# A change to a kernel

A Trainium2 kernel in raw Bass. Each change is traced through the code before it is run; then its result is given, and at the end why.

## The inputs

From the reference program:

~~~python
kernel_name = 'mk_adaln_d1_jaxref_r8_9ac680'
_drawn_inputs = setup_inputs
def setup_inputs(seed: int=0):
    np.random.seed(seed)
    _w = jnp.asarray
    def _L0_attn_setup():
        import jax, jax.numpy as jnp
        import numpy as np
        B, S, D = (1, 512, 128)
        H, W = (16, 64)
        HD = D // H
        key = jax.random.key(seed)
        k1, k2, k3 = jax.random.split(key, 3)
        x = jax.random.normal(k1, (B, S, D), dtype=jnp.float32)
        w_qkv = jax.random.normal(k2, (D, 3 * D), dtype=jnp.float32) * 0.02
        w_out = jax.random.normal(k3, (D, D), dtype=jnp.float32) * 0.02
        return {'x': x, 'w_qkv': w_qkv, 'w_out': w_out}
    _L0_attn_in = _L0_attn_setup()
    def _L0_ffn_setup():
        import jax, jax.numpy as jnp
        import numpy as np
        DIM = 128
        HID = 352
        E = 8
        TOPK = 2
        B, S = (4, 128)
        key = jax.random.key(seed)
        k_x, k_g, k1, k2, k3 = jax.random.split(key, 5)
        scale_d = 1.0 / np.sqrt(DIM)
        scale_h = 1.0 / np.sqrt(HID)
        return {'x': jax.random.normal(k_x, (B, S, DIM), dtype=jnp.float32), 'Wg': jax.random.normal(k_g, (E, DIM), dtype=jnp.float32) * scale_d, 'W1': jax.random.normal(k1, (E, HID, DIM), dtype=jnp.float32) * scale_d, 'W3': jax.random.normal(k3, (E, HID, DIM), dtype=jnp.float32) * scale_d, 'W2': jax.random.normal(k2, (E, DIM, HID), dtype=jnp.float32) * scale_h}
    _L0_ffn_in = _L0_ffn_setup()
    _L0_c = _w((lambda *s: np.random.randn(*s).astype(np.float32) * 0.05)(8, 128))
    _L0_wmod = _w((lambda *s: np.random.randn(*s).astype(np.float32) * 0.05)(128, 6 * 128) * 128 ** (-0.5))
    _d = {'L0_attn_x': _L0_attn_in['x'], 'L0_attn_w_qkv': _L0_attn_in['w_qkv'], 'L0_attn_w_out': _L0_attn_in['w_out'], 'L0_ffn_Wg': _L0_ffn_in['Wg'], 'L0_ffn_W1': _L0_ffn_in['W1'], 'L0_ffn_W3': _L0_ffn_in['W3'], 'L0_ffn_W2': _L0_ffn_in['W2'], 'L0_c': _L0_c, 'L0_wmod': _L0_wmod}
    _x0 = _d['L0_attn_x']
    _d['L0_attn_x'] = jax.random.normal(jax.random.fold_in(jax.random.key(seed), 1), (8, 256, 128), dtype=_x0.dtype)
    del _x0
    return _d
def setup_inputs(seed=0):
    import zlib
    import numpy as np
    out = dict(_drawn_inputs(seed))
    spreads = {}
    factors = {'L0_attn_w_qkv': 8.0, 'L0_attn_w_out': 8.0}
    for name, (base, spread) in spreads.items():
        noise = np.random.default_rng([zlib.crc32(name.encode()), seed]).standard_normal(out[name].shape)
        drawn = base * np.exp(spread * noise) if base else spread * noise
        out[name] = jnp.asarray(drawn.astype(out[name].dtype))
    for name, factor in factors.items():
        out[name] = (out[name] * factor).astype(out[name].dtype)
    return out
~~~

## The kernel

This version passes the check below. Parts that the changes do not touch are left out, as marked.

~~~python
from contextlib import ExitStack
import concourse.bass as bass
from concourse import mybir
F32 = mybir.dt.float32
BF16 = mybir.dt.bfloat16
I32 = mybir.dt.int32
U32 = mybir.dt.uint32
ALU = mybir.AluOpType
ACT = mybir.ActivationFunctionType
AX_X = mybir.AxisListType.X
P = 128
B, S, D = 8, 256, 128
H, W = 16, 64
HD = D // H
E, TOPK, HID = 8, 2, 352
EPS = 1e-5
NT = B * S // P
TOKENS = B * S
REGION = TOKENS + P
N_ROWS = E * REGION + P
N_SLOTS = -(-(TOPK * TOKENS // P + E - 1) // 4) * 4
COUNTED = B - 3
N_EARLY = (COUNTED * TOPK * S - E * (P - 1)) // P
N_MID = ((B - 1) * TOPK * S - E * (P - 1)) // P - N_EARLY
N_FIRST = N_EARLY + N_MID
N_LATE = N_SLOTS - N_FIRST
# ... lines 27 to 30 left out
HIDP = 384
KT = HIDP // P
WE = 2 * HID + KT * D
# ... lines 34 to 41 left out
def _columns(table, names):
    at = 0
    for name, n in names:
        table[name] = (at, at + n)
        at += n
    return at
N_CF = _columns(CF, [("ident", P), ("headmask", H), ("iota8", E), ("base8", E), ("tokid", 2 * NT),
                     ("padrow", PAY), ("half", NT)])
N_CR = _columns(CR, [("steps", E * NT), ("tri8", E * E), ("slot", N_LATE * E), ("region", E), ("fours", N_LATE // 4)])
N_CB = _columns(CB, [("ident", P), ("before", P), ("ones", P), ("region", E), ("late", 4 * W), ("none", 4 * W)])
CB_USED = CB["late"][0] + W
def build(nc, x, c_t, wqkv, wout, wmod, wg_t, we, cf, cr, cb, out):
    routed = nc.dram_tensor("routed", [N_ROWS, PAY], F32, kind="Internal").ap()
    ranked = nc.dram_tensor("ranked", [TOPK * TOKENS, D], F32, kind="Internal").ap()
    mod_rows = nc.dram_tensor("mod_rows", [B, 4 * D], F32, kind="Internal").ap()
    with ExitStack() as ctx:
        def sb(name, shape, dt=F32):
            return ctx.enter_context(nc.sbuf_tensor(name, shape, dt))
        def sem(name):
            return ctx.enter_context(nc.semaphore(name))
        pairs = [ctx.enter_context(nc.psum_tensor(f"pair{i}", [P, 1024], F32)) for i in range(4)]
        bank = [pairs[i // 2][:, (i % 2) * 512:(i % 2) * 512 + 512] for i in range(8)]
        X, Y, Z = pairs[0], pairs[1], pairs[2]
        Z0, Z1, M0, M1 = bank[4], bank[5], bank[6], bank[7]
# ... lines 66 to 72 stand in the diff
        ct_sb = sb("ct_sb", [P, B])
        wqkv_sb = sb("wqkv_sb", [P, 3 * D])
        wout_sb = sb("wout_sb", [P, D])
        wmod_sb = sb("wmod_sb", [P, 6 * D])
        wg_sb = sb("wg_sb", [P, E])
        we_sb = sb("we_sb", [P, E * WE])
        silu_c = sb("silu_c", [P, B])
        warm = sb("warm", [P, 1])
        idle = sb("idle", [P, 512], BF16)
        mod_t = sb("mod_t", [P, 2 * B])
# ... lines 83 to 101 left out
        nd = sb("nd", [P, 4, 4, 32])
# ... lines 103 to 134 left out
        jump = sb("jump", [1, E])
        hop = sb("hop", [1, E])
        ge = sb("ge", [1, N_LATE, E])
        ge_t = sb("ge_t", [1, N_LATE, E])
        slot_e = sb("slot_e", [1, N_LATE])
        slot_t = sb("slot_t", [1, N_LATE])
        fours = sb("fours", [1, 1])
        begun = sb("begun", [1, N_LATE // 4])
        table = sb("table", [1, 2 * N_SLOTS + E + 1], I32)
        xt_in = [sb(f"xt_in{i}", [P, PAY]) for i in range(4)]
# ... lines 145 to 152 stand in the diff
        fin_b = sb("fin_b", [P, NT, D])
        spread = sb("spread", [P, NT, TOPK, P])
        ex = sb("ex", [P, NT])
        exd = sb("exd", [P, NT])
        w_hi = sb("w_hi", [P, NT])
        w_lo = sb("w_lo", [P, NT])
        def cf_(name, rows=P):
            a, z = CF[name]
            return cf_sb[0:rows, a:z]
        def cr_(name):
# ... lines 163 to 167 left out
        ident, ident_b, headmask = cf_("ident"), cb_("ident"), cf_("headmask")
        ones_b = cb_("ones")
        late = cb_sb[:, CB["late"][0]:CB["late"][0] + W]
        nd_high = nd[:, :, :, :].rearrange("p s j i -> p (s j i)").bitcast(BF16).rearrange(
# ... lines 172 to 191 left out
        ld_e = sem("ld_e")
# ... lines 193 to 202 left out
        zeroed = sem("zeroed")
# ... lines 204 to 235 left out
        ont_done = sem("ont_done")
        ont_copied = sem("ont_copied")
        woutg_ready = sem("woutg_ready")
        y_done = sem("y_done")
        x2_ready = sem("x2_ready")
# ... lines 241 to 248 left out
        h2t_copied = sem("h2t_copied")
        gate_done = sem("gate_done")
        sc8_ready = sem("sc8_ready")
# ... lines 252 to 254 left out
        hot_ready = sem("hot_ready")
        hot2_ready = sem("hot2_ready")
        prefix_done = sem("prefix_done")
        junk_ready = sem("junk_ready")
# ... lines 259 to 262 left out
        count_read = sem("count_read")
        table_ready = sem("table_ready")
        ends_ready = sem("ends_ready")
        fours_counted = sem("fours_counted")
        fours_ready = sem("fours_ready")
        padded = [sem(f"padded{i}") for i in range(2)]
        xt_loaded = [sem(f"xt_loaded{i}") for i in range(4)]
        xt_done = sem("xt_done")
        xt_copied = sem("xt_copied")
        ix_ready = sem("ix_ready")
        h1_done = sem("h1_done")
# ... lines 274 to 281 stand in the diff
        fin_in = [sem(f"fin_in{i}") for i in range(PARTS)]
        ex_ready = sem("ex_ready")
        w_ready = sem("w_ready")
        hi_spread = sem("hi_spread")
        lo_spread = sem("lo_spread")
        summed = sem("summed")
        gated_part = [sem(f"gated_part{i}") for i in range(PARTS)]
        part_done = [sem(f"part_done{i}") for i in range(PARTS)]
        fin_out = sem("fin_out")
        block = ctx.enter_context(nc.Block())
        def counter(eng, name):
            r = eng.alloc_register(f"{name}_count")
            eng.reg_mov(r, 0)
            return r
        def finish_part(eng, i):
            part = slice(PART * i, PART * i + PART)
            eng.wait_ge(gated_part[i], 1)
            eng.tensor_tensor(fin_b[:, part, :], fin_b[:, part, :], x_all[:, part, :], ALU.add).then_inc(part_done[i], 1)
        def late_fours(eng):
            eng.wait_ge(fours_ready, 1)
            return eng.value_load(table[0:1, 2 * N_SLOTS + E:2 * N_SLOTS + E + 1],
                                  min_val=(TOPK * TOKENS // P - N_FIRST) // 4, max_val=N_LATE // 4)
        WARM = (7, 3, 2, 3, 22)
        def pad(eng, e, done):
            row = eng.value_load(table[0:1, 2 * N_SLOTS + e:2 * N_SLOTS + e + 1], min_val=0, max_val=N_ROWS - P)
# ... lines 307 to 313 stand in the diff
            aside = aside or (lambda i, at: None)
            for s in range(-2, STRAIGHT):
                if s == STRAIGHT - 1:
                    n = late_fours(eng)
                step(s, s % 4, [c for c, d in STAGES if s + d >= 0], lambda at: aside(s + 2, at))
# ... lines 319 to 326 stand in the diff
            return not isinstance(s, int) or s >= n
        @block.sync
        def _(sp):
            xv = x.rearrange("b (a p) d -> p (b a) d", p=P)
            sp.dma_start(x_all[:, 0:2, :], xv[:, 0:2, :]).then_inc(ld_x0, 16)
            sp.dma_start(x_all[:, 2:4, :], xv[:, 2:4, :]).then_inc(ld_x1, 16)
            sp.dma_start(cf_sb[:, :], cf).then_inc(ld_f, 16)
            sp.dma_start(wmod_sb[:, 2 * D:6 * D], wmod[:, 2 * D:6 * D]).then_inc(ld_m, 16)
            sp.dma_start(cb_sb[:, :], cb[:, 0:CB_USED]).then_inc(ld_b, 16)
            sp.dma_start(x_all[:, 4:NT, :], xv[:, 4:NT, :]).then_inc(ld_x, 16)
# ... lines 337 to 344 left out
            for g in range(G):
# ... lines 346 to 351 left out
                if g < len(WE_PIECES):
                    a, z = WE_PIECES[g]
                    sp.dma_start(we_sb[:, a:z], we[:, a:z]).then_inc(ld_e, 16)
            def load(s, r):
                if after(s, 4):
                    sp.wait_ge(xt_done, s - 3)
                    sp.wait_ge(ix_ready, s - 3)
                row = sp.value_load(table[0:1, bass.ds(s, 1)], min_val=0, max_val=N_ROWS - P)
                sp.dma_start(xt_in[r][:, :], routed[bass.ds(row, P), :]).then_inc(xt_loaded[r], 16)
            sp.wait_ge(table_ready, 1)
            for r in range(2):
                sp.wait_ge(scattered[r], 16 + 64 * ((COUNTED + 1 - r) // 2))
            for s in range(N_EARLY):
                load(s, s % 4)
            sp.wait_ge(table_ready, 2)
# ... lines 367 to 369 left out
            for s in range(N_EARLY, N_FIRST):
                load(s, s % 4)
                if s == N_EARLY:
                    sp.wait_ge(ends_ready, 1)
                if s - N_EARLY < len(sp_pads):
                    pad(sp, sp_pads[s - N_EARLY], padded[0])
            sp.wait_ge(table_ready, 3)
# ... lines 377 to 381 left out
            with sp.Fori(N_FIRST // 4, n_fours + N_FIRST // 4) as k:
                for r in range(4):
                    load(k * 4 + r, r)
            for r in range(4):
                sp.wait_ge(y_out[r], n_fours * 16 + 4 * N_FIRST)
# ... lines 387 to 398 left out
        def _(pe):
            mm = pe.matmul
            def warm_up(n):
                for _ in range(n):
                    mm(bank[2], idle[:, 0:P], idle[:, :], start=True, stop=True)
            def norm_t(b, m):
                pe.wait_ge(normed_ready, b + 1)
                pe.transpose(m[:, 0:P], normed[:, 0, :], ident)
                pe.transpose(m[:, P:2 * P], normed[:, 1, :], ident).then_inc(nt_done, 1)
            def project_qk(b):
                pe.wait_ge(ht_ready, b + 1)
                mm(M0[:, 0:S], wqkv_sb[:, 0:D], h_t[:, :], start=True, stop=True)
                mm(M0[:, S:2 * S], wqkv_sb[:, D:2 * D], h_t[:, :], start=True, stop=True).then_inc(qk_done, 1)
            def project_v():
                for t in range(2):
                    last = mm(M1[:, t * P:(t + 1) * P], h_t[:, t * P:(t + 1) * P], wqkv_sb[:, 2 * D:3 * D],
                              start=True, stop=True)
                last.then_inc(v_done, 1)
            def scores(g):
# ... lines 418 to 423 left out
                for n in range(2):
                    for a in range(2):
                        for i in range(2):
                            sv = S_BANKS[2 * i + n].rearrange("p (s k) -> p s k", s=4)
                            mm(half(sv, a)[:, :, W:2 * W], half(ident_b, i)[:, 64 * i:64 * i + 64],
                               half(late, i).unsqueeze(1).to_broadcast([W, 4, W]), start=True, stop=False,
                               skip_group_check=True)
# ... lines 431 to 436 left out
                for a in range(2):
                    c = 2 * pair + a
                    for j in range(4):
                        last = mm(half(S_BANKS[j], a), group(q_sb, j)[:, c * W:c * W + W],
                                  group(km[par], j)[:, :, c * W:c * W + 2 * W], start=False, stop=True,
                                  skip_group_check=True)
                last.then_inc(s_done, 1)
            def neg_max_t(g):
                pe.wait_ge(nd_ready, g + 1)
                for quad in range(4):
                    last = mm(M1[:, quad * P:quad * P + P], nd_high[:, quad, :, :, 1].rearrange("p j i -> p (j i)"), ident_b, start=True, stop=True)
                last.then_inc(t_done, 1)
            def scores_t(g):
# ... lines 450 to 458 left out
                if pair == 0 and b >= 2:
                    pe.wait_ge(h2t_copied, b - 1)
                if pair == 1 and b >= 1:
                    pe.wait_ge(ont_copied, b)
                if pair == 0:
                    pe.wait_ge(qm_ready, b + 1)
                for j in range(4):
                    mm(F_BANKS[j], group(ones_b, j), group(negt, j), start=True, stop=False, skip_group_check=True)
                for a in range(2):
                    c = 2 * pair + a
                    for j in range(4):
                        fv = F_BANKS[j].rearrange("p (s q) -> p s q", s=4)
                        mm(fv[:, :, a * W:(a + 1) * W], group(k_sb[par], j)[:, c * W:c * W + 2 * W],
                           group(qm[par], j)[:, :, c * W:(c + 1) * W], start=False, stop=False, skip_group_check=True)
                for n in range(2):
                    for i in range(2):
                        fv = F_BANKS[2 * i + n].rearrange("p (s q) -> p s q", s=8)
                        one = half(ident_b, i)[:, 64 * i:64 * i + 64].unsqueeze(1).to_broadcast([W, 8, W])
                        last = mm(half(fv, 1), half(late, i), one, start=False, stop=True, skip_group_check=True)
                last.then_inc(f_done, 1)
            def pv(g):
# ... lines 480 to 483 left out
                for quad in range(4):
                    for a in range(2):
# ... lines 486 to 488 left out
                        for j in range(4):
                            last = mm(group(Z0, j)[:, at:at + W], v_lane[par][:, c * H + 4 * j + quad, low:low + 32],
                                      pt[:, j, quad * P + a * W:quad * P + a * W + W], start=(quad == 0 and a == 0),
                                      stop=(quad % 2 == 1), skip_group_check=True)
                last.then_inc(pv_done, 1)
            def output_t(e):
                pe.wait_ge(o_copied, 2 * e + 2)
                for p in range(2):
                    for r in range(2):
                        at = (2 * p + r) * P
                        last = pe.transpose(M0[:, at:at + P], o_sb[:, p, r, :], ident)
                last.then_inc(rt_done, 1)
            def on_transpose(e, m):
                pe.wait_ge(on_ready, e + 1)
                for p in range(2):
                    last = pe.transpose(m[:, p * P:(p + 1) * P], o_n[:, p, :], ident)
                last.then_inc(ont_done, 1)
            def out_project(e, m):
                pe.wait_ge(ont_copied, e + 1)
                pe.wait_ge(woutg_ready, e + 1)
                for p in range(2):
                    last = mm(m[:, p * D:(p + 1) * D], on_t[:, p, :], wout_g[:, :], start=True, stop=True,
                              skip_group_check=True)
                last.then_inc(y_done, 1)
            def h2_transpose(e, m):
                pe.wait_ge(h2_ready, e + 1)
                for p in range(2):
                    last = pe.transpose(m[:, p * P:(p + 1) * P], pay[e % 2][:, p, 0, 0:D], ident)
                last.then_inc(h2t_done, 1)
            PREFIX_AT = 2 * P
            def gate(e, m):
                pe.wait_ge(h2t_copied, e + 1)
                for p in range(2):
                    last = mm(gate_scores(m)[:, p, :], h2_t[:, p, :], wg_sb[:, :], start=True, stop=True,
                              skip_group_check=True)
                last.then_inc(gate_done, 1)
            def prefix(e, m):
                pe.wait_ge(hot_ready, e + 1)
                for p in range(2):
                    at = m[:, PREFIX_AT + p * E:PREFIX_AT + (p + 1) * E]
                    mm(at, cb_("before"), hot_b[:, p, :], start=True, stop=False, skip_group_check=True)
                    if p:
                        mm(at, ones_b, hot_b[:, 0, :], start=False, stop=False, skip_group_check=True)
                    last = mm(at, ones_b, hot_sum[:, :], start=False, stop=True, skip_group_check=True)
                last.then_inc(prefix_done, 1)
            def count(m):
                mm(m[:, 0:E], ones_b, hot_sum[:, :], start=True, stop=True).then_inc(count_done, 1)
            def period0(b):
                if 1 <= b < B:
                    scores(2 * b + 1)
                if b >= 2:
                    pe.wait_ge(exp_z, 2 * b)
                    h2_transpose(b - 2, Z1)
# ... lines 542 to 552 left out
                if b == B - 1:
                    pe.wait_ge(rows_ready, COUNTED)
                    count(M1)
                if b + 1 < B:
                    pe.wait_ge(k_copied, b + 2)
                if b >= 2:
                    pe.wait_ge(x2_ready, b - 1)
                if b >= 1:
                    output_t(b - 1)
                if b >= 2:
                    gate(b - 2, M0)
                if b < B:
                    if b + 1 < B:
                        pe.wait_ge(v_copied, b + 2)
                    else:
                        pe.wait_ge(count_read, 1)
                    neg_max_t(2 * b + 1)
            def period1(b):
# ... lines 571 to 575 left out
                if b >= 1:
                    pe.wait_ge(exp_z, 2 * b + 1)
                    on_transpose(b - 1, Z1)
                pv(2 * b)
                if b >= 2:
                    pe.wait_ge(sc8_ready, b - 1)
                    prefix(b - 2, M0)
                if b >= 1:
                    out_project(b - 1, M0)
                scores_t(2 * b + 1)
                if b >= 1:
                    pe.wait_ge(x2_ready, b)
                if b >= 2:
                    pe.wait_ge(junk_ready, b - 1)
# ... lines 590 to 597 left out
            mm(Z0[:, 0:B], wmod_sb[:, D:2 * D], silu_c[:, :], start=True, stop=True)
            mm(Z0[:, B:2 * B], wmod_sb[:, 0:D], silu_c[:, :], start=True, stop=True).then_inc(mod_t_mm, 1)
# ... lines 600 to 606 left out
            mm(Z0[:, 0:S], wqkv_sb[:, D:2 * D], h_t[:, :], start=True, stop=True).then_inc(kz_done, 1)
# ... lines 608 to 613 left out
            pe.wait_ge(ld_m, 16)
            mm(Z1[0:B, :], silu_c[:, :], wmod_sb[:, 2 * D:6 * D], start=True, stop=True).then_inc(mod_mm, 1)
            scores(1)
            pe.wait_ge(v_copied, 1)
            neg_max_t(0)
            pe.wait_ge(k_copied, 1)
            project_qk(1)
            pe.wait_ge(mod_copied, 1)
            pe.wait_ge(ld_o, 64)
            for b in range(B):
# ... lines 624 to 708 stand in the diff
                mm(at, ones_b, hot_2[:, :], start=False, stop=True, skip_group_check=True).then_inc(count_done, 1)
            over_slots(pe, step, aside)
            warm_up(WARM[4])
            for i in range(PARTS):
                pe.wait_ge(hi_spread, i + 1)
                pe.wait_ge(lo_spread, i + 1)
                pe.wait_ge(fin_in[i], 16)
                for t in range(PART * i, PART * (i + 1)):
                    at = bank[i][:, (t - PART * i) * D:(t - PART * i + 1) * D]
                    mm(at, spread[:, t, 0, :], fin_y[:, t, 0, :], start=True, stop=False)
                    last = mm(at, spread[:, t, 1, :], fin_y[:, t, 1, :], start=False, stop=True)
                last.then_inc(summed, 1)
        @block.scalar
        def _(act):
# ... lines 723 to 726 left out
            act.activation(silu_c[:, :], ct_sb[:, :], ACT.Silu).then_inc(silu_done, 1)
# ... lines 728 to 734 left out
            def copy_qk(b):
# ... lines 736 to 741 left out
                act.copy(k_to[:, 0:W], M0[:, S:S + 1].to_broadcast([P, W]))
                act.copy(k_to[:, W:WIN], M0[:, S:2 * S]).then_inc(k_copied, 1)
            def copy_v(b):
# ... lines 745 to 749 left out
                act.copy(to[:, :, 1, :, :], v)
                act.copy(to[W:2 * W, :, 0, :, :], v[0:W])
                act.copy(to[0:W, 1, 0, :, :], v[W:2 * W, 0, :, :]).then_inc(v_copied, 1)
# ... lines 753 to 757 left out
            def copy_neg_max(g):
                act.wait_ge(t_done, g + 1)
                act.copy(negt[:, :], M1).then_inc(negt_ready, 1)
            def copy_output(g):
# ... lines 762 to 764 left out
                act.copy(o_sb[:, g % 2, :, :].rearrange("p r q -> p (r q)"), Z0[:, 0:2 * P]).then_inc(o_copied, 1)
            def copy_on_t(e, m):
                act.wait_ge(ont_done, e + 1)
                act.copy(on_t[:, :, :].rearrange("p a d -> p (a d)"), m[:, 0:2 * P]).then_inc(ont_copied, 1)
            def copy_pay(e):
                act.wait_ge(h2_ready, e + 1)
                act.copy(pay[e % 2][:, :, 1, 0:D], pay[e % 2][:, :, 0, 0:D]).then_inc(pay_ready, 1)
            def copy_h2t(e, m):
                act.wait_ge(h2t_done, e + 1)
                act.copy(h2_t[:, :, :].rearrange("p a d -> p (a d)"), m[:, 0:2 * P]).then_inc(h2t_copied, 1)
            def period0(b):
                if b >= 2:
                    copy_h2t(b - 2, Z1)
# ... lines 778 to 789 left out
            def period1(b):
                if b >= 1:
                    copy_on_t(b - 1, Z1)
# ... lines 793 to 803 left out
            act.wait_ge(zeroed, 1)
# ... lines 805 to 809 left out
            act.wait_ge(mod_mm, 1)
            act.copy(mod_raw[:, :, :], Z1[0:B, :].rearrange("b (k d) -> b k d", k=4)[:, 0:4:3, :])
            act.activation(mod_s[:, D:2 * D], Z1[0:B, 2 * D:3 * D], ACT.Copy, bias=1.0)
            act.copy(mod_s[:, 2 * D:3 * D], Z1[0:B, D:2 * D]).then_inc(mod_copied, 1)
            copy_neg_max(0)
            for b in range(B):
                period0(b)
                period1(b)
            def silu_h1(s, r):
                n = (r + 1) % 2
# ... lines 820 to 827 stand in the diff
                if "x" in stages:
                    act.wait_ge(xt_done, s + 3)
                    if after(s, 0):
# ... lines 831 to 848 stand in the diff
                    if i == 1:
                        period0(B)
                        silu_h1(-1, 3)
                        copy_pay(B - 2)
                    if i == 5:
                        copy_pay(B - 1)
                    if 11 <= i < 11 + len(ACT_PADS):
                        if i == 11:
                            act.wait_ge(ends_ready, 1)
# ... lines 858 to 862 left out
            for i in range(PARTS):
                for t in range(PART * i, PART * (i + 1)):
                    last = act.activation(spread[:, t, 1, :], ident, ACT.Copy, scale=w_lo[:, t:t + 1])
                last.then_inc(lo_spread, 1)
        @block.vector
        def _(dve):
            links = [0]
            def link(ins):
                links[0] += 1
# ... lines 872 to 881 stand in the diff
                    last = dve.bn_stats(stats[:, i, :], x_all[:, i, :])
                link(last)
                for i in range(t, t + n):
                    last = dve.bn_aggr(mv[:, 2 * i:2 * i + 2], stats[:, i, :])
                link(last)
                dve.tensor_scalar(veps[:, t:t + n], mv[:, :].rearrange("p (t k) -> p t k", k=2)[:, t:t + n, 1],
                                  EPS, None, ALU.add).then_inc(var_ready, 1)
            def norm(b, group_n):
                dve.wait_ge(rstd_ready, group_n)
# ... lines 891 to 897 left out
            def neg_max(g):
# ... lines 899 to 901 left out
                for half, (src, done) in enumerate(((X, max_x), (Y, max_y))):
                    dve.tensor_reduce(nd[:, :, 2 * half:2 * half + 2, 0].rearrange("p s j -> p j s"),
# ... lines 904 to 906 left out
                dve.tensor_tensor(nd[:, :, :, 1], nd[:, :, :, 0], nd_high[:, :, :, 0, 1],
                                  ALU.subtract).then_inc(rest_ready, 1)
                dve.wait_ge(rest_ready, g + 1)
                dve.tensor_tensor(nd[:, :, :, 2], nd[:, :, :, 1], nd_high[:, :, :, 1, 1],
# ... lines 911 to 921 left out
            def add_residual(e, m):
                dve.wait_ge(y_done, e + 1)
                x2 = x_all[:, 2 * e:2 * e + 2, :]
                dve.tensor_tensor(x2, m[:, 0:2 * D].rearrange("p (a d) -> p a d", a=2), x2, ALU.add).then_inc(x2_ready, 1)
            def stats_2(e):
                dve.wait_ge(x2_ready, e + 1)
# ... lines 928 to 957 left out
            def choose_experts(e, m):
                dve.wait_ge(gate_done, e + 1)
                dve.tensor_copy(sc8[:, :, :], gate_scores(m)).then_inc(sc8_ready, 1)
                dve.wait_ge(sc8_ready, e + 1)
                for p in range(2):
                    last = dve.max(top8[:, p, :], sc8[:, p, :])
                last.then_inc(top8_ready, 1)
                dve.wait_ge(top8_ready, e + 1)
                for p in range(2):
                    last = dve.max_index(ix8[:, p, :], top8[:, p, :], sc8[:, p, :])
                last.then_inc(ix8_ready, 1)
                dve.tensor_copy(top_v[:, 2 * e:2 * e + 2, :], top8[:, :, 0:TOPK])
                dve.wait_ge(ix8_ready, e + 1)
                dve.tensor_tensor(hot[:, :, :, :], ix8[:, :, 0:TOPK].unsqueeze(3).to_broadcast([P, 2, TOPK, E]),
                                  cf_("iota8").unsqueeze(1).unsqueeze(1).to_broadcast([P, 2, TOPK, E]),
                                  ALU.is_equal).then_inc(hot1_ready, 1)
                dve.wait_ge(hot1_ready, e + 1)
                dve.tensor_tensor(hot_b[:, :, :], hot[:, :, 0, :], hot[:, :, 1, :], ALU.add).then_inc(hot_ready, 1)
                dve.wait_ge(hot_ready, e + 1)
                dve.tensor_tensor(hot_2[:, :], hot_b[:, 0, :], hot_b[:, 1, :], ALU.add).then_inc(hot2_ready, 1)
            def place_rows(e, m):
                dve.wait_ge(prefix_done, e + 1)
                dve.tensor_tensor(junk[:, :, :, :], hot[:, :, :, :],
                                  m[:, PREFIX_AT:PREFIX_AT + 2 * E].rearrange("p (a e) -> p a e", a=2).unsqueeze(2)
                                  .to_broadcast([P, 2, TOPK, E]), ALU.mult).then_inc(junk_ready, 1)
            def choose_rows(e):
                dve.wait_ge(hot2_ready, e + 1)
                dve.tensor_tensor(hot_sum[:, :], hot_sum[:, :], hot_2[:, :], ALU.add)
                dve.wait_ge(junk_ready, e + 1)
# ... lines 987 to 989 left out
            def read_counts(m, n):
                dve.wait_ge(count_done, n)
                dve.tensor_copy(ends[:, :], m[0:1, 0:E]).then_inc(count_read, 1)
            def table_tiles(n, part):
                dve.wait_ge(count_read, n)
# ... lines 995 to 1012 left out
            def table_rows(n, first):
# ... lines 1014 to 1018 left out
                dve.tensor_scalar(table[:, N_SLOTS + first:N_SLOTS + first + n], slot_e[:, 0:n], float(WE), None, ALU.mult)
                dve.tensor_scalar(table[:, first:first + n], slot_t[:, 0:n], float(E * REGION // P), float(P),
                                  ALU.min, ALU.mult).then_inc(table_ready, 1)
# ... lines 1022 to 1049 left out
            dve.wait_ge(zeroed, 1)
# ... lines 1051 to 1064 left out
            def period0(b):
                if b < B:
                    neg_max(2 * b + 1)
                if b == B - 1:
                    read_counts(M1, 1)
                if b >= 1:
                    divide_output(b - 1)
                if b >= 2:
                    choose_experts(b - 2, M0)
# ... lines 1074 to 1079 left out
            def period1(b):
# ... lines 1081 to 1085 left out
                if b == B - 1:
                    table_tiles(1, P - 1)
                    table_sums(1)
                    table_passed(N_EARLY)
                    table_rows(N_EARLY, 0)
                if b >= 1:
                    add_residual(b - 1, M0)
                if b >= 2:
                    place_rows(b - 2, M0)
# ... lines 1095 to 1106 left out
            def difference():
                dve.tensor_tensor(exd[:, :], top_v[:, :, 1], top_v[:, :, 0], ALU.subtract).then_inc(ex_ready, 1)
            def rank_weights():
                dve.wait_ge(ex_ready, 2)
                link(dve.tensor_scalar(exd[:, :], ex[:, :], 1.0, None, ALU.add))
                link(dve.reciprocal(w_hi[:, :], exd[:, :]))
                dve.tensor_tensor(w_lo[:, :], ex[:, :], w_hi[:, :], ALU.mult).then_inc(w_ready, 1)
            def aside(i, at):
                if i == 1 and at == "c":
                    period0(B)
# ... lines 1117 to 1124 stand in the diff
                    if at == "c":
                        aggregate_2(B - 1)
                        variance_2(B - 1)
                if i == 4:
# ... lines 1129 to 1135 stand in the diff
                        table_tiles(2, P - 1)
                    if at == "c":
# ... lines 1138 to 1144 stand in the diff
                    if at == "a":
                        table_rows(N_MID, N_EARLY)
                    if at == "c":
# ... lines 1148 to 1155 stand in the diff
                        choose_rows(B - 1)
                if i == 9:
                    if at == "a":
                        table_tiles(3, 0)
                    if at == "c":
                        table_sums(3)
                if i == 10:
                    if at == "a":
                        table_passed(N_LATE)
                    if at == "c":
                        table_rows(N_LATE, N_FIRST)
                        link(dve.tensor_scalar(begun[:, :], cr_("fours"), cum_e[:, E - 1:E], None, ALU.is_lt))
                        dve.tensor_reduce(fours[:, :], begun[:, :], AX_X, ALU.add).then_inc(fours_counted, 1)
                if i == 11 and at == "a":
# ... lines 1170 to 1184 stand in the diff
                    q = (r + 1) % 4
                    dve.wait_ge(xt_loaded[q], (s + 1 - q) * 4 + 16)
# ... lines 1187 to 1197 stand in the diff
            dve.wait_ge(w_ready, 1)
            for i in range(PARTS):
                for t in range(PART * i, PART * (i + 1)):
                    last = dve.tensor_scalar(spread[:, t, 0, :], ident, w_hi[:, t:t + 1], None, ALU.mult)
                last.then_inc(hi_spread, 1)
            for i in range(PARTS):
                part = slice(PART * i, PART * i + PART)
                dve.wait_ge(summed, i + 1)
                dve.tensor_tensor(fin_b[:, part, :], bank[i][:, 0:PART * D].rearrange("p (t d) -> p t d", d=D),
# ... lines 1207 to 1211 left out
        def _(pool):
# ... lines 1213 to 1227 left out
            def inv_std(count, t, n):
                pool.wait_ge(var_ready, count)
# ... lines 1230 to 1257 left out
            def scatter(e, p, k):
                at = bass.IndirectOffsetOnAxis(ap=row_u[e % 2][:, 2 * p + k:2 * p + k + 1], axis=0)
# ... lines 1260 to 1304 left out
            def store(s, q):
                pool.reg_add(slots, slots, 1)
                pool.wait_ge(ld_f, 16)
                pool.wait_ge(ye_copied, slots)
                pool.wait_ge(ix_ready, slots)
                pool.indirect_dma_start(ranked[:, :], bass.IndirectOffsetOnAxis(ap=ranks_of(s, q)[:, 0:1], axis=0),
                                        y_sb[q][:, :], None, bounds_check=TOPK * TOKENS - 1,
                                        oob_is_err=False).then_inc(y_out[q], 16)
# ... lines 1313 to 1322 left out
            for s in range(10, N_FIRST):
                store(s, s % 4)
            with pool.Fori(N_FIRST // 4, late_fours(pool) + N_FIRST // 4) as k:
# ... lines 1326 to 1329 left out
def constants():
# ... lines 1331 to 1334 left out
    put("ident", np.eye(P))
# ... lines 1336 to 1350 left out
    put("ident", np.eye(P))
# ... lines 1352 to 1358 left out
def kernel(L0_attn_x, L0_attn_w_qkv, L0_attn_w_out, L0_ffn_Wg, L0_ffn_W1, L0_ffn_W3, L0_ffn_W2, L0_c, L0_wmod):
# ... lines 1360 to 1365 left out
    w2t = np.zeros((E, HIDP, D), np.float32)
    w2t[:, :HID] = w2.transpose(0, 2, 1)
    w2t = w2t.reshape(E, KT, P, D).transpose(2, 0, 1, 3).reshape(P, E, KT * D)
    we = np.concatenate([w1.transpose(2, 0, 1), w3.transpose(2, 0, 1), w2t], axis=2).reshape(P, E * WE)
# ... lines 1370 to 1380 left out
~~~

## The check

Each version is built for the chip and then run in the instruction-level simulator with its race detector on. The run must end, and the outputs must be finite and agree with the reference within bounds. A version can fail by a data race, a semaphore race, a deadlock, NaN or inf, wrong values, a read of memory that it has not written, or a refusal by the build. The simulator fills memory that was never written with NaN and refuses most reads of bytes that still belong to an earlier tile.

## Change 1, to the kernel above

~~~diff
--- before.py
+++ after.py
@@ -66,7 +66,7 @@
         S_BANKS = (bank[0], bank[1], bank[2], bank[3])
         F_BANKS = (bank[0], bank[1], bank[4], bank[5])
         XT_BANK, H1_BANK, H3_BANK = bank[2], (bank[3], bank[0]), (bank[7], bank[1])
-        GT_BANK, Y_BANK = (bank[5], bank[4]), bank[6]
+        Y_BANK, LAST = (bank[5], bank[4]), bank[6]
         cf_sb = sb("cf_sb", [P, N_CF])
         cr_sb = sb("cr_sb", [1, N_CR])
         cb_sb = sb("cb_sb", [P, CB_USED], BF16)
@@ -145,8 +145,8 @@
         ix_u = [sb(f"ix_u{i}", [P, 1], U32) for i in range(4)]
         ix_first = [sb(f"ix_first{i}", [P, 1], U32) for i in range(N_FIRST)]
         x_t = [sb(f"x_t{i}", [P, P]) for i in range(2)]
-        act1 = [sb(f"act1_{i}", [P, HID]) for i in range(2)]
-        gated = [sb(f"gated{i}", [P, HIDP]) for i in range(2)]
+        w13 = [sb(f"w13_{i}", [P, HID + HIDP]) for i in range(4)]
+        act1_t = [sb(f"act1_t{i}", [P, HIDP]) for i in range(2)]
         gated_t = [sb(f"gated_t{i}", [P, HIDP]) for i in range(2)]
         y_sb = [sb(f"y_sb{i}", [P, D]) for i in range(4)]
         fin_y = sb("fin_y", [P, NT, TOPK, D])
@@ -274,8 +274,8 @@
         h3_done = sem("h3_done")
         act1_ready = sem("act1_ready")
         gated_ready = sem("gated_ready")
-        gt_done = sem("gt_done")
-        gt_copied = sem("gt_copied")
+        w1_copied = sem("w1_copied")
+        w3_copied = sem("w3_copied")
         ye_done = sem("ye_done")
         ye_copied = sem("ye_copied")
         y_out = [sem(f"y_out{i}") for i in range(4)]
@@ -307,7 +307,7 @@
             eng.dma_start(routed[bass.ds(row, P), :], cf_("padrow")).then_inc(done, 16)
         ACT_PADS = (5, 6, 7)
         WE_PIECES = [(k * E * WE // 14, (k + 1) * E * WE // 14) for k in range(14)]
-        STAGES = (("x", 2), ("h", 1), ("t", 0), ("y", -1))
+        STAGES = (("x", 2), ("h", 1), ("y", 0))
         LOOPED = N_FIRST - 3
         STRAIGHT = LOOPED + 4
         def over_slots(eng, step, aside=None):
@@ -319,8 +319,12 @@
             with eng.Fori(1, n) as k:
                 for r in range(4):
                     step(k * 4 + (LOOPED + r), (LOOPED + r) % 4, [c for c, _ in STAGES], lambda at: None)
-            for r in range(4):
+            for r in range(3):
                 step(n * 4 + (LOOPED + r), (LOOPED + r) % 4, [c for c, d in STAGES if d < 3 - r], lambda at: None)
+        def slot_weights(eng, r, s):
+            if isinstance(s, int) and s in (0, N_EARLY, N_FIRST):
+                eng.wait_ge(table_ready, 1 + (0, N_EARLY, N_FIRST).index(s))
+            eng.reg_load(r, table[0:1, bass.ds(s + N_SLOTS, 1)])
         def ranks_of(s, q):
             return ix_first[s] if isinstance(s, int) and s < N_FIRST else ix_u[q]
         def after(s, n):
@@ -624,85 +628,71 @@
                 period0(b)
                 period1(b)
             pe.wait_ge(ld_e, 16 * len(WE_PIECES))
-            pe.wait_ge(table_ready, 1)
             w_at = [pe.alloc_register(f"w_at{q}") for q in range(4)]
-            def weights(q, at, n):
+            def w2_rows(q, k, n):
                 w = pe.snap(w_at[q], min_val=0, max_val=(E - 1) * WE)
-                return we_sb[:, bass.ds(w + at, n)]
+                return we_sb[0:n, bass.ds(w + (2 * HID + k * D), D)]
             def step(s, r, stages, aside):
                 if "h" in stages:
                     n = (r + 1) % 2
                     pe.wait_ge(xt_copied, s + 2)
-                    mm(H1_BANK[n][:, 0:HID], x_t[n][:, :], weights((r + 1) % 4, 0, HID), start=True,
-                       stop=True).then_inc(h1_done, 1)
+                    q = (r + 1) % 4
+                    pe.wait_ge(w1_copied, s + 2)
+                    pe.wait_ge(w3_copied, s + 2)
+                    for k in range(KT):
+                        last = mm(H1_BANK[n][:, k * P:(k + 1) * P], w13[q][:, k * P:(k + 1) * P], x_t[n][:, :],
+                                  start=True, stop=True, skip_group_check=True)
+                    last.then_inc(h1_done, 1)
                     aside("mid")
-                    mm(H3_BANK[n][:, 0:HID], x_t[n][:, :], weights((r + 1) % 4, HID, HID), start=True,
-                       stop=True).then_inc(h3_done, 1)
-                if "t" in stages:
-                    pe.wait_ge(gated_ready, s + 1)
                     for k in range(KT):
-                        last = pe.transpose(GT_BANK[r % 2][:, k * P:(k + 1) * P],
-                                            gated[r % 2][:, k * P:(k + 1) * P], ident)
-                    last.then_inc(gt_done, 1)
+                        last = mm(H3_BANK[n][:, k * P:(k + 1) * P], w13[q][:, HID + k * P:HID + (k + 1) * P], x_t[n][:, :],
+                                  start=True, stop=True, skip_group_check=True)
+                    last.then_inc(h3_done, 1)
                 if "x" in stages:
                     q = (r + 2) % 4
-                    if isinstance(s, int) and s + 2 == N_EARLY:
-                        pe.wait_ge(table_ready, 2)
-                    if isinstance(s, int) and s + 2 == N_FIRST:
-                        pe.wait_ge(table_ready, 3)
-                    pe.reg_load(w_at[q], table[0:1, bass.ds(s + (2 + N_SLOTS), 1)])
+                    slot_weights(pe, w_at[q], s + 2)
                     pe.wait_ge(xt_loaded[q], (s + 2 - q) * 4 + 16)
                     aside("before x")
                     pe.transpose(XT_BANK[:, 0:P], xt_in[q][:, 0:D], ident).then_inc(xt_done, 1)
                 if "y" in stages:
-                    n = (r - 1) % 2
-                    pe.wait_ge(gt_copied, s)
+                    n = r % 2
+                    pe.wait_ge(gated_ready, s + 1)
                     if after(s, 2):
                         pe.wait_ge(ye_copied, s - 1)
                     for k in range(KT):
-                        last = mm(Y_BANK[:, 0:D], gated_t[n][:, k * P:(k + 1) * P],
-                                  weights((r - 1) % 4, 2 * HID + k * D, D), start=(k == 0), stop=(k == KT - 1))
+                        hid = min(P, HID - k * P)
+                        last = mm(Y_BANK[n][:, 0:D], gated_t[n][0:hid, k * P:(k + 1) * P],
+                                  w2_rows(r % 4, k, hid), start=(k == 0), stop=(k == KT - 1))
                     last.then_inc(ye_done, 1)
                 aside("end")
             def aside(i, at):
                 if at == "mid":
                     if i == 2:
-                        on_transpose(B - 1, XT_BANK)
+                        pe.wait_ge(sc8_ready, B - 1)
+                        on_transpose(B - 1, LAST)
                     if i == 4:
+                        pe.wait_ge(x2_ready, B)
                         pe.wait_ge(rows_ready, B - 1)
-                        count(XT_BANK)
+                        count(LAST)
                     if i == 5:
-                        h2_transpose(B - 1, XT_BANK)
+                        pe.wait_ge(count_read, 2)
+                        h2_transpose(B - 1, LAST)
                     if i == 6:
-                        gate(B - 1, XT_BANK)
+                        gate(B - 1, LAST)
                     if i == 8:
-                        prefix(B - 1, XT_BANK)
+                        pe.wait_ge(sc8_ready, B)
+                        prefix(B - 1, LAST)
                         pe.wait_ge(hot2_ready, B)
-                        count_all(XT_BANK)
+                        count_all(LAST)
                 if at == "before x":
                     if i == 0:
                         pe.wait_ge(max_y, G)
-                    if i == 2:
-                        pe.wait_ge(ont_copied, B)
-                    if i == 3:
-                        pe.wait_ge(x2_ready, B)
-                        pe.wait_ge(junk_ready, B - 1)
-                    if i == 4:
-                        pe.wait_ge(count_read, 2)
-                    if i == 5:
-                        pe.wait_ge(h2t_copied, B)
-                    if i == 6:
-                        pe.wait_ge(sc8_ready, B)
-                    if i == 8:
-                        pe.wait_ge(junk_ready, B)
-                        pe.wait_ge(count_read, 3)
                 if at == "end":
                     if i == 1:
                         period0(B)
                     if i == 2:
-                        pe.wait_ge(xt_copied, i + 1)
-                        prefix(B - 2, XT_BANK)
-                        out_project(B - 1, XT_BANK)
+                        prefix(B - 2, LAST)
+                        out_project(B - 1, LAST)
             def count_all(m):
                 at = m[:, 0:E]
                 mm(at, ones_b, hot_sum[:, :], start=True, stop=False, skip_group_check=True)
@@ -820,8 +810,18 @@
                 act.wait_ge(h1_done, s + 2)
                 if after(s, 1):
                     act.wait_ge(gated_ready, s)
-                act.activation(act1[n][:, :], H1_BANK[n][:, 0:HID], ACT.Silu).then_inc(act1_ready, 1)
+                act.activation(act1_t[n][:, :], H1_BANK[n][:, 0:HIDP], ACT.Silu).then_inc(act1_ready, 1)
+            w1_at = act.alloc_register("w1_at")
+            def copy_w1(s, q):
+                slot_weights(act, w1_at, s)
+                if after(s, 4):
+                    act.wait_ge(h3_done, s - 3)
+                at = act.snap(w1_at, min_val=0, max_val=(E - 1) * WE)
+                act.copy(w13[q][:, 0:HID], we_sb[:, bass.ds(at, HID)]).then_inc(w1_copied, 1)
+            act.wait_ge(ld_e, 16 * len(WE_PIECES))
             def step(s, r, stages, aside):
+                if "x" in stages:
+                    copy_w1(s + 2, (r + 2) % 4)
                 if "h" in stages and after(s, 0):
                     silu_h1(s, r)
                 aside("mid")
@@ -831,18 +831,17 @@
                         act.wait_ge(h3_done, s + 1)
                     act.copy(x_t[r % 2][:, :], XT_BANK[:, 0:P]).then_inc(xt_copied, 1)
                 if "y" in stages:
-                    q = (r - 1) % 4
-                    act.wait_ge(ye_done, s)
-                    if after(s, 5):
-                        act.wait_ge(y_out[q], (s - 1 - q) * 4)
-                    act.copy(y_sb[q][:, :], Y_BANK[:, 0:D]).then_inc(ye_copied, 1)
+                    act.wait_ge(ye_done, s + 1)
+                    if after(s, 4):
+                        act.wait_ge(y_out[r], (s - r) * 4)
+                    act.copy(y_sb[r][:, :], Y_BANK[r % 2][:, 0:D]).then_inc(ye_copied, 1)
                 aside("end")
             def aside(i, at):
                 if at == "mid":
                     if i == 2:
-                        copy_on_t(B - 1, XT_BANK)
+                        copy_on_t(B - 1, LAST)
                     if i == 5:
-                        copy_h2t(B - 1, XT_BANK)
+                        copy_h2t(B - 1, LAST)
                 if at == "end":
                     if i == 0:
                         exp_to(G - 1, 1)
@@ -872,10 +871,7 @@
                 ins.then_inc(dve_link, 1)
                 dve.wait_ge(dve_link, links[0])
             dve.memset(idle[:, :], 0.0).then_inc(idle_ready, 1)
-            dve.memset(nd[:, :, :, :].rearrange("p s j i -> p (s j i)"), 0.0)
-            for i in range(2):
-                last = dve.memset(gated[i][:, HID:HIDP], 0.0)
-            last.then_inc(zeroed, 1)
+            dve.memset(nd[:, :, :, :].rearrange("p s j i -> p (s j i)"), 0.0).then_inc(zeroed, 1)
             dve.memset(v_lane[1][:, 0:2 * H, :].rearrange("p h e -> p (h e)"), 0.0).then_inc(lane_half, 1)
             def norm_stats(t, n):
                 for i in range(t, t + n):
@@ -1117,8 +1113,8 @@
                     table_used(N_EARLY, True)
                 if i == 3:
                     if at == "a":
-                        add_residual(B - 1, XT_BANK)
-                        place_rows(B - 2, XT_BANK)
+                        add_residual(B - 1, LAST)
+                        place_rows(B - 2, LAST)
                     if at == "b":
                         stats_2(B - 1)
                         choose_rows(B - 2)
@@ -1129,7 +1125,7 @@
                     if at == "a":
                         centre_2(B - 1)
                     if at == "b":
-                        read_counts(XT_BANK, 2)
+                        read_counts(LAST, 2)
                         modulate_2(B - 1)
                 if i == 5:
                     if at == "a":
@@ -1138,7 +1134,7 @@
                         table_sums(2)
                 if i == 6:
                     if at == "b":
-                        choose_experts(B - 1, XT_BANK)
+                        choose_experts(B - 1, LAST)
                     if at == "c":
                         table_passed(N_MID)
                 if i == 7:
@@ -1148,8 +1144,8 @@
                         table_used(N_MID, False)
                 if i == 8:
                     if at == "b":
-                        read_counts(XT_BANK, 3)
-                        place_rows(B - 1, XT_BANK)
+                        read_counts(LAST, 3)
+                        place_rows(B - 1, LAST)
                         dve.wait_ge(count_read, 3)
                         dve.tensor_copy(table[:, 2 * N_SLOTS:2 * N_SLOTS + E], ends[:, :]).then_inc(ends_ready, 1)
                     if at == "c":
@@ -1170,15 +1166,25 @@
                     dve.wait_ge(fours_counted, 1)
                     dve.tensor_copy(table[:, 2 * N_SLOTS + E:], fours[:, :]).then_inc(fours_ready, 1)
                     difference()
+            w3_at = dve.alloc_register("w3_at")
+            def copy_w3(s, q):
+                slot_weights(dve, w3_at, s)
+                if after(s, 4):
+                    dve.wait_ge(h3_done, s - 3)
+                at = dve.snap(w3_at, min_val=0, max_val=(E - 1) * WE)
+                dve.tensor_copy(w13[q][:, HID:], we_sb[:, bass.ds(at + HID, HIDP)]).then_inc(w3_copied, 1)
+            dve.wait_ge(ld_e, 16 * len(WE_PIECES))
             def step(s, r, stages, aside):
+                if "x" in stages:
+                    copy_w3(s + 2, (r + 2) % 4)
                 aside("a")
                 if "h" in stages:
                     n = (r + 1) % 2
                     dve.wait_ge(h3_done, s + 2)
                     dve.wait_ge(act1_ready, s + 2)
                     if after(s, 1):
-                        dve.wait_ge(gt_done, s)
-                    dve.tensor_tensor(gated[n][:, 0:HID], H3_BANK[n][:, 0:HID], act1[n][:, :],
+                        dve.wait_ge(ye_done, s)
+                    dve.tensor_tensor(gated_t[n][:, :], H3_BANK[n][:, 0:HIDP], act1_t[n][:, :],
                                       ALU.mult).then_inc(gated_ready, 1)
                 aside("b")
                 if "h" in stages:
@@ -1187,11 +1193,6 @@
                     if after(s, N_FIRST + 3):
                         dve.wait_ge(y_out[q], (s + 1 - q) * 4)
                     dve.tensor_copy(ranks_of(s + 1, q)[:, :], xt_in[q][:, D:D + 1]).then_inc(ix_ready, 1)
-                if "t" in stages:
-                    dve.wait_ge(gt_done, s + 1)
-                    if after(s, 2):
-                        dve.wait_ge(ye_done, s - 1)
-                    dve.tensor_copy(gated_t[r % 2][:, :], GT_BANK[r % 2][:, 0:HIDP]).then_inc(gt_copied, 1)
                 aside("c")
             over_slots(dve, step, aside)
             rank_weights()
~~~

### Trace

1. The hunks, in the diff's order.
 - Banks: GT_BANK goes. Y_BANK becomes bank 5/bank 4 and LAST is bank 6 (M0).
 - SBUF: act1 and gated go; w13 (4 x [128, 736]) and act1_t (2 x [128, 384]) come.
 - Semaphores: gt_done and gt_copied go; w1_copied and w3_copied come.
 - STAGES: x at 2, h at 1, y at 0. The tail has three steps, and slot_weights is new.
 - PE: H1 and H3 are computed transposed from w13. The "t" stage goes, y moves one step earlier, and the asides move from XT_BANK to LAST with different waits.
 - ACT: copy_w1, silu width 384, y one step earlier.
 - DVE: the memset of gated is dropped, copy_w3 is added, the product goes straight to gated_t, and asides use LAST.

2. Space. w13 takes 4 x 2944 = 11776 B and act1_t 3072 B; removed are 2816 + 3072 B. Growth is 8960 B per partition. The full total cannot be formed because declarations are left out; the large visible ones (we_sb 34816, spread 16384, fin_y 16384, w13 11776, fin_b 8192) are far from 208 KiB.

3. Layout. H1 chunk k uses `w13[q][:, k * P:(k + 1) * P]` as stationary [D, hidden] and x_t [D, tokens], giving [hidden, tokens]. Chunk 2 covers columns 256..383, so 32 columns are w3's. Are they written? PE waits both `w1_copied` and `w3_copied` at s+2, so yes. H3 chunk 2 covers w13 columns 608..735; copy_w3 fills 352..735 from `at + HID` for 384 columns, the last 32 being the start of w2. These are finite. The y product takes `hid = min(P, HID - k * P)` = 128, 128, 96 partitions of both operands, so rows 96..127 are never used. w2 row p, block k is hidden k*128+p, which matches. The highest column is 7616+704+384 = 8704, the end of we_sb.

4. Slot counts. N_EARLY = (2560-1016)//128 = 12, N_MID = 20-12 = 8, N_FIRST = 20, N_SLOTS = 40, N_LATE = 20, LOOPED = 17, STRAIGHT = 21. Straight steps run s = -2..20 and the loop starts at s = 21. The tail runs 4n+17 (x, h, y), 4n+18 (h, y), 4n+19 (y). Slots end at 4n+19, so each is loaded, computed and output once.

5. slot_weights: waits of table_ready 2 at slot 12 (s=10) and 3 at slot 20 (s=18). Can DVE block on itself? It writes table part 2 at i=7 (s=5) and part 3 at i=10 (s=8), both earlier in its own order. No.

6. w13 reuse: slot j overwrites slot j-4 after `h3_done, s - 3`; slot j-4 makes that count j-3. H3 is the later reader, and the skill's tensor engine page says matmuls complete in program order, so H1 is covered. Slot 4 at s=2 needs h3_done 1, given in PE step -1. The register w_at[q], loaded for slot s+2, is next overwritten at slot s+6, after y of slot s+2.

7. Ring check. PE step s, h needs xt_copied, w1_copied and w3_copied at s+2, all from step s-1 of ACT and DVE. PE y needs gated_ready s+1, from DVE step s-1. DVE step s needs h3_done s+2 (PE step s, before y) and ye_done s (PE step s-1). ACT y needs ye_done s+1, after its x copy. Every edge points backwards in (step, stage), so no cycle.

8. Buffer reuse. H1/H3 bank n for slot s+1 replaces slot s-1; PE step s-1 waited `gated_ready` = s in its y, and the product follows silu through act1_ready. gated_t for slot s+1 waits ye_done s, and act1_t waits gated_ready s. Y_BANK waits ye_copied s-1, which is slot s-2. y_sb[r] waits y_out (s-r)*4: at s=4, r=0 this is 16, one store. All agree.

9. First uses of Y banks. Bank 5 (Z1) is written at s=0. PE ran period0(B) at i=1, whose gate waits h2t_copied B-1, so ACT has finished reading Z1. Bank 4 (Z0) at s=1 follows output_t, which waits o_copied 2B. Banks 0 and 1 at step 0 follow xt_copied 2, which ACT gives after exp_to(G-1, 1).

10. `zeroed`: one increment remains, now on the nd memset; the readers wait for 1. gated needs no zero columns any more.

11. Asides on LAST. At i=2 mid, on_transpose(B-1) waits sc8_ready B-1 and on_ready B, so the gate scores in M0 have been read; divide_output's body is left out, but on_ready is its outcome. DVE gives both in step -1, so PE step 0 cannot block it. At i=4, count waits x2_ready B and rows_ready B-1. At i=5, count_read 2. At i=6, gate waits h2t_copied B. At i=8, sc8_ready B. DVE at i=8 reads counts before place_rows, so count_done 3 precedes both reads.

12. At i=2 end the old waits `ont_copied, B` (before x) and `xt_copied, i + 1` are gone. PE issues `prefix(B - 2, LAST)` into columns 256..271 after waiting only hot_ready B-1, which DVE gave in step -1. ACT's `copy_on_t(B - 1, LAST)` reads columns 0..255. Does anything order them? PE's waits in between are xt_loaded and gated_ready 1, neither of which follows that copy. out_project waits ont_copied but comes after prefix. So the same bank and quadrants may see an ACT read and a PE write, in disjoint bytes. The skill's PSUM page says such a pair collides when simultaneous.

13. Likelihood of overlap. After on_transpose PE still runs three fp32 H3 matmuls, an x transpose and three Y matmuls before prefix. ACT's silu of slot 1 was released before on_transpose, and then only a 256-column copy follows. The copy is likely finished first. The bytes do not overlap. In period0, `gate(b - 2, M0)` also follows `output_t(b - 1)` into M0 with no PE wait for DVE's division; whether the omitted division waits gate_done is unseen, so that case settles nothing.

14. Remaining: the fin banks and the warm-up on bank 2 come after the last xt_copied wait. we_sb is read by ACT and DVE only after ld_e at 16*14.

15. Weighing. Values, counts and rings close. The riskiest new access is prefix(B-2, LAST) beside copy_on_t: unordered in one bank, with disjoint bytes and a comfortable time gap. out_project, which does overwrite those bytes, is closed by `pe.wait_ge(ont_copied, e + 1)`. The forecast is a pass, with a bank race as the main alternative.

Verdict before the run: it passes the check (chance of passing: 66 in 100).

### Result

The version failed with a data race.

~~~text
PsumBankConflict: PSUM bank conflict (core 0): PE WRITE(pair3) and the earlier Activation READ(pair3) both use PSUM bank 6, partitions 0-31, and nothing orders them: the earlier instruction is Activation instruction #157 and engine PE is only synchronized with Activation instructions through #153.
Prior Instruction I-3940 : ACT TensorCopy wait:S[ont_done]>=8 out=[dt.float32@on_t_set:[[256, 128], [1, 256]]] in=[dt.float32@pair3_set:[[1024, 128], [1, 256]]]  update:S[ont_copied]++1
Current Instruction I-2316 :  PE Matmult wait:S[hot_ready]>=7 out=[dt.float32@pair3_set+256:[[1024, 128], [1, 8]]] in=[dt.bfloat16@hot_b_set:[[16, 128], [1, 8]], dt.bfloat16@cb_sb_set+128:[[456, 128], [1, 128]]] start_tensor_calc=True stop_tensor_calc=False tile_size=(128, 128) tile_position=(0, 0) 
~~~

## Trying a fix

Step 12 found this fault. `ont_done` >= 8 marks `copy_on_t(B - 1, LAST)`, Activation #157; `hot_ready` >= 7 and `pair3_set+256` mark `prefix(B - 2, LAST)`, both in bank 6. PE is synchronized only through #153, so `prefix` needs the removed wait for `ont_copied` in front of it.

~~~diff
--- before.py
+++ after.py
@@ -692,4 +692,5 @@
                         period0(B)
                     if i == 2:
+                        pe.wait_ge(ont_copied, B)
                         prefix(B - 2, LAST)
                         out_project(B - 1, LAST)
~~~

The wait for 8 puts the ACT read before both `prefix` matmuls. It cannot add a deadlock, because `out_project` waits for the same count next and nothing ACT needs lies between. The later writes to `LAST` in `aside` follow `x2_ready` and `rows_ready`, `count_read`, `h2t_copied` and `sc8_ready`, which cover the readers before them. `rows_ready` likely follows `junk_ready` in left-out lines. A fault in slots the run had not reached is the remaining risk. Chance of passing: 85 in 100.

The patched version passed the check.

The pass confirms that the added wait cures the fault: it orders ACT's copy before everything that `prefix` writes; the patched version was not run on a chip. The forecast's "both `prefix` matmuls" is false: the helper issues five. Its reading of `rows_ready` guessed at left-out lines and said so. The printed lines would also let the wait stand where the old one stood, before x at i == 2; that was not run.

## Why change 1 failed

The deciding rule is that of the Trainium skill's PSUM page: simultaneous access by two engines to one bank and quadrant raises PSUM_COLLISION even at disjoint columns, and colliding reads mostly return wrong data. A chip is harmed if the two overlap in time; no run shows whether they do. Before the change, both helpers used XT_BANK, and the "before x" wait at i == 2 ordered them.

The trace in hindsight. Step 12 found the exact pair and the two removed waits. Step 13 then closed it by likely timing: "The copy is likely finished first." An estimate orders nothing, and the check includes a race detector, so a missing wait is enough. The estimate was also incomplete: ahead of the silu of slot 1, ACT still has `copy_pay(B - 2)` and the `copy_w1` of slot 2 in its own order after the last work that PE has waited for.

Step 13 also offered "The bytes do not overlap", although step 12 had just cited the PSUM page, where columns do not matter. The question to settle was whether any PE wait between `on_transpose(B - 1, LAST)` and `prefix(B - 2, LAST)` follows that copy; step 12 had answered no. Step 15 should have forecast a data race.

Step 11 is loose: `on_ready` B does not follow from DVE's step -1 in printed lines, since the body of `divide_output` is left out. Step 9 rightly credits `gate` with clearing Z1: `gate(b - 2, M0)` at b = B waits for `h2t_copied` B-1. Step 13's comparison with `gate` beside the division rests on an unseen wait and, as it said, settles nothing.

To carry over. When work moves to another PSUM bank or a wait is dropped, look for an order, direct or through other engines' waits, between any two accesses by different engines to one bank and quadrant, reads included; disjoint columns or a likely time gap do not close it.
